# Producing the rounded high half of the expert weights with casting GpSimd DMAs instead of ScalarE copies

A Trainium2 kernel in raw Bass, reviewed for correctness before it was run.

## The reference

~~~python
import numpy as np
import jax
import jax.numpy as jnp
def _softmax(x, axis=-1):
    return jax.nn.softmax(x, axis=axis)
def _gelu(x):
    return jax.nn.gelu(x, approximate=True)
def _silu(x):
    return jax.nn.silu(x)
def _sigmoid(x):
    return jax.nn.sigmoid(x)
def _layernorm(x, axis=-1, eps=1e-05):
    m = jnp.mean(x, axis=axis, keepdims=True)
    v = jnp.var(x, axis=axis, keepdims=True)
    return (x - m) / jnp.sqrt(v + eps)
def _scatter_add(tgt, idx, src, axis=0):
    return tgt.at[idx].add(src)
def _segment_sum(src, seg, n):
    return jax.ops.segment_sum(src, seg, n)
kernel_name = 'mk_adj_ffn_d1_adj_r2_c44228'
def setup_inputs(seed: int=0):
    np.random.seed(seed)
    _w = jnp.asarray
    def _rec_inputs():
        import jax
        import jax.numpy as jnp
        _gk = jax.random.key(seed)
        x = -0.0001546 + 1 * jax.random.normal(jax.random.fold_in(_gk, 1), (128, 128, 128), jnp.float32)
        _a = jax.random.bernoulli(jax.random.fold_in(_gk, 2), 0.125, (128, 128))
        _a = jnp.logical_or(_a, jnp.swapaxes(_a, -1, -2))
        _a = jnp.logical_or(_a, jnp.eye(128, dtype=bool))
        _af = _a.astype(jnp.float32)
        _af = _af * jax.random.uniform(jax.random.fold_in(_gk, 3), (128, 128), jnp.float32, 0.05, 0.999927)
        adj = _af
        return (x, adj)
    x, adj = _rec_inputs()
    def _L0_gnn_setup():
        import jax, jax.numpy as jnp
        import numpy as np
        B, N, D = (2048, 128, 128)
        key = jax.random.key(seed)
        ks = jax.random.split(key, 6)
        return {'label': jax.random.normal(ks[0], (B, N, D), dtype=jnp.float32), 'adj_in': jax.random.uniform(ks[1], (N, N), dtype=jnp.float32), 'adj_out': jax.random.uniform(ks[2], (N, N), dtype=jnp.float32), 'edge_bias': jnp.zeros((N, D), dtype=jnp.float32), 'gate_weight': jax.random.normal(ks[3], (D, 1), dtype=jnp.float32) * (6.0 / (D + 1)) ** 0.5, 'bias_gate': jnp.zeros((N, 1), dtype=jnp.float32), 'out_edge_bias': jnp.zeros((N, D), dtype=jnp.float32), 'out_gate_weight': jax.random.normal(ks[4], (D, 1), dtype=jnp.float32) * (6.0 / (D + 1)) ** 0.5, 'out_bias_gate': jnp.zeros((N, 1), dtype=jnp.float32), 'loop_gate': jax.random.normal(ks[5], (D, 1), dtype=jnp.float32) * (6.0 / (D + 1)) ** 0.5}
    _L0_gnn_all = _L0_gnn_setup()
    _L0_gnn_in = {k: v for k, v in _L0_gnn_all.items() if k in ('edge_bias', 'gate_weight', 'bias_gate', 'out_edge_bias', 'out_gate_weight', 'out_bias_gate', 'loop_gate')}
    del _L0_gnn_all
    def _L0_ffn_setup():
        import jax, jax.numpy as jnp
        import numpy as np
        TOP_K = 2
        key = jax.random.key(seed)
        ks = jax.random.split(key, 4)
        B, L, D, H, E = (8, 2048, 128, 512, 8)
        s = 0.02
        return {'x': jax.random.normal(ks[0], (B, L, D), jnp.float32), 'Wg': jax.random.normal(ks[1], (D, E), jnp.float32) * s, 'bg': jnp.zeros((E,), jnp.float32), 'W1': jax.random.normal(ks[2], (E, D, H), jnp.float32) * s, 'b1': jnp.zeros((E, H), jnp.float32), 'W2': jax.random.normal(ks[3], (E, H, D), jnp.float32) * s, 'b2': jnp.zeros((E, D), jnp.float32)}
    _L0_ffn_all = _L0_ffn_setup()
    _L0_ffn_in = {k: v for k, v in _L0_ffn_all.items() if k in ('Wg', 'bg', 'W1', 'b1', 'W2', 'b2')}
    del _L0_ffn_all
    return {'x': x, 'adj': adj, 'L0_gnn_edge_bias': _L0_gnn_in['edge_bias'], 'L0_gnn_gate_weight': _L0_gnn_in['gate_weight'], 'L0_gnn_bias_gate': _L0_gnn_in['bias_gate'], 'L0_gnn_out_edge_bias': _L0_gnn_in['out_edge_bias'], 'L0_gnn_out_gate_weight': _L0_gnn_in['out_gate_weight'], 'L0_gnn_out_bias_gate': _L0_gnn_in['out_bias_gate'], 'L0_gnn_loop_gate': _L0_gnn_in['loop_gate'], 'L0_ffn_Wg': _L0_ffn_in['Wg'], 'L0_ffn_bg': _L0_ffn_in['bg'], 'L0_ffn_W1': _L0_ffn_in['W1'], 'L0_ffn_b1': _L0_ffn_in['b1'], 'L0_ffn_W2': _L0_ffn_in['W2'], 'L0_ffn_b2': _L0_ffn_in['b2']}
def reference(x, adj, L0_gnn_edge_bias, L0_gnn_gate_weight, L0_gnn_bias_gate, L0_gnn_out_edge_bias, L0_gnn_out_gate_weight, L0_gnn_out_bias_gate, L0_gnn_loop_gate, L0_ffn_Wg, L0_ffn_bg, L0_ffn_W1, L0_ffn_b1, L0_ffn_W2, L0_ffn_b2):
    import jax
    import jax.numpy as jnp
    def _L0_gnn_ref(label, adj_in, adj_out, edge_bias, gate_weight, bias_gate, out_edge_bias, out_gate_weight, out_bias_gate, loop_gate):
        import jax, jax.numpy as jnp
        import numpy as np
        B, N, D = (2048, 128, 128)
        h = label
        origin = jax.lax.stop_gradient(jnp.where(adj_in <= 0, adj_in, 1.0))
        h_in = jnp.einsum('mn,bnd->bmd', origin * adj_in, h)
        in_gate = jnp.einsum('bnd,do->bno', h, gate_weight) + bias_gate
        msg_in = (h_in + edge_bias) * jax.nn.sigmoid(in_gate)
        h_out = jnp.einsum('mn,bnd->bmd', origin.T * adj_out, h)
        out_gate = jnp.einsum('bnd,do->bno', h, out_gate_weight) + out_bias_gate
        msg_out = (h_out + out_edge_bias) * jax.nn.sigmoid(out_gate)
        lp_gate = jnp.einsum('bnd,do->bno', h, loop_gate)
        msg_loop = h * jax.nn.sigmoid(lp_gate)
        return jax.nn.relu(msg_in + msg_out + msg_loop)
    def _L0_ffn_ref(x, Wg, bg, W1, b1, W2, b2):
        import jax, jax.numpy as jnp
        import numpy as np
        TOP_K = 2
        B, L, D = x.shape
        E = W1.shape[0]
        xf = x.reshape(-1, D)
        gate_logits = xf @ Wg + bg
        top_w, top_i = jax.lax.top_k(gate_logits, TOP_K)
        top_w = jax.nn.softmax(top_w, axis=-1)
        w_dense = jnp.sum(jax.nn.one_hot(top_i, E, dtype=xf.dtype) * top_w[..., None], axis=1)
        out = jnp.zeros_like(xf)
        for e in range(E):
            h = jax.nn.gelu(xf @ W1[e] + b1[e], approximate=False)
            out = out + w_dense[:, e:e + 1] * (h @ W2[e] + b2[e])
        return out.reshape(B, L, D)
    x = x + _L0_gnn_ref(_layernorm(x, axis=-1), adj, adj, L0_gnn_edge_bias, L0_gnn_gate_weight, L0_gnn_bias_gate, L0_gnn_out_edge_bias, L0_gnn_out_gate_weight, L0_gnn_out_bias_gate, L0_gnn_loop_gate)
    x = x + _L0_ffn_ref(_layernorm(x, axis=-1), L0_ffn_Wg, L0_ffn_bg, L0_ffn_W1, L0_ffn_b1, L0_ffn_W2, L0_ffn_b2)
    return x
_drawn_inputs = setup_inputs
def setup_inputs(seed=0):
    import zlib
    import numpy as np
    out = dict(_drawn_inputs(seed))
    spreads = {'L0_gnn_edge_bias': (0.0, 0.555),
     'L0_gnn_bias_gate': (0.0, 0.628),
     'L0_gnn_out_edge_bias': (0.0, 0.557),
     'L0_gnn_out_bias_gate': (0.0, 0.628),
     'L0_ffn_bg': (0.0, 0.554),
     'L0_ffn_b1': (0.0, 0.8),
     'L0_ffn_b2': (0.0, 0.351)}
    factors = {'L0_ffn_W1': 4.59, 'L0_ffn_W2': 4.187}
    for name, (base, spread) in spreads.items():
        noise = np.random.default_rng([zlib.crc32(name.encode()), seed]).standard_normal(out[name].shape)
        drawn = base * np.exp(spread * noise) if base else spread * noise
        out[name] = jnp.asarray(drawn.astype(out[name].dtype))
    for name, factor in factors.items():
        out[name] = (out[name] * factor).astype(out[name].dtype)
    return out
~~~

## The kernel before

This version passed the check below.

Parts that the change does not touch are left out, as marked.

~~~python
from contextlib import ExitStack
import concourse.bass as bass
from concourse import mybir
F32 = mybir.dt.float32
F32R = mybir.dt.float32r
BF16 = mybir.dt.bfloat16
I32 = mybir.dt.int32
U32 = mybir.dt.uint32
ALU = mybir.AluOpType
ACT = mybir.ActivationFunctionType
AX_X = mybir.AxisListType.X
P = 128
G = 8
E = 8
EPS = 1e-5
RSQRT_SEED = float(0x5F3759DF)
TILE = 256
BLK = TILE // P
ROW = 2 * P + 4
W_AT, NEXT_AT, TOKEN_AT = 2 * P, 2 * P + 2, 2 * P + 3
PASSES = 2
NREG = PASSES * E
BIG = float(1 << 23)
class Turn:
# ... lines 25 to 35 left out
    def real(self):
        return not isinstance(self.index, int) or 0 <= self.index < self.total
def wait_turn(eng, sem, each, turn, more):
    value = turn.group * (each * turn.unroll) + (each * turn.step + more)
    if not isinstance(value, int) or value > 0:
        eng.wait_ge(sem, value)
def wait_slot(eng, sems, each, turn, more):
# ... lines 43 to 56 left out
def program(nc, x, x_turned, adj, edges, gate_weights, gate_biases, Wg, bg, W1, W2, biases, out):
    N, NB, D = x.shape
    H = W1.shape[2]
    assert N == P and D == P and NB % (4 * G) == 0 and W1.shape[1] == E
    FC = H // P
    CHUNKS = NB // G
    TOKENS = NB * N
    NU = TOKENS // TILE + E - 2
    UNITS = PASSES * NU
    HIGH = (E - 2) * TOKENS
    NROWS = 2 * (E - 1) * TOKENS + TILE
    UA, UT = 4, 16
    WR, BR, GR, AHEAD = 2, 8, 16, 4
    EARLY = [2 * AHEAD, 3 * AHEAD]
    IN, BACK = 3, 4
    LATE = 1
    PART = CHUNKS - 4
    RING = 5
    assert CHUNKS % UA == 0 and E == 8 and NU <= P and 16 * NROWS < 1 << 24
    LAG = 6
    TURNS = CHUNKS + LAG
    CUT = NU // UT
    LOAD_SPANS = [(1, CUT), (CUT + 1, UNITS // UT)]
    def unit_at(k):
        return Turn(k // UT, k % UT, UT, UNITS)
    ALL = 48 * (UNITS // 48 + 1)
# ... lines 83 to 90 left out
    w_dram = nc.dram_tensor("w_split", (E, 2, P, 2 * H), F32).ap()
    rows = nc.dram_tensor("rows", (NROWS, ROW), F32).ap()
    out_rows = out.rearrange("b n d -> (b n) d")
    with ExitStack() as ctx:
        def sb(name, shape, dt=F32):
            return ctx.enter_context(nc.sbuf_tensor(name, list(shape), dt))
        def sem(name):
            return ctx.enter_context(nc.semaphore(name))
        bank = ctx.enter_context(nc.psum_tensor("bank", [P, 8, 512], F32))
# ... lines 100 to 179 left out
        b_t = sb("b_t", [P, BR, FC + 1])
        assert GR * BLK == 4 * G and (PART - 1) % RING == 1 and GR == 4 * AHEAD
        got = row[:, 1:5].rearrange("p r (s j) k -> p (r s) j k", j=BLK)
        got_i = got.bitcast(I32)
# ... lines 184 to 189 left out
        y_t = sb("y_t", [P, BACK, TILE])
        assert FC * TILE == 2 * H and WR == 2 and G * ROW >= 4 * H
        w_raw = []
        for held in (row[:, 3], row[:, 4]):
            w_raw += [held.rearrange("p g k -> p (g k)")[:, 2 * H * k:2 * H * (k + 1)] for k in range(2)]
        w_raw += [act_f[:, k].rearrange("p c m -> p (c m)") for k in range(2)]
        w_raw = [held.rearrange("p (e h) -> p e h", e=2) for held in w_raw] + [w_in[:, k] for k in range(2)]
        w_hi = [w_up[:, k] for k in range(E // 2)] + [held[:, k] for held in (w1_t, w2_t) for k in range(WR)]
        zero = ends_rep[:].rearrange("p i k t -> p (i k t)")[:, 0:ROW]
        ps_t = bank[:, 0:2, :].rearrange("p k (g m) -> p k g m", g=4)
# ... lines 200 to 216 left out
            return bank[:, bank_of_rows(t.index), 0:TILE]
        s_const = sem("pool_constants")
        s_iota = sem("iota_copies")
        s_small = sem("small_inputs_loaded")
        s_adjin = sem("adj_loaded")
        s_blank = sem("first_rows_of_regions_cleared")
        s_adjt = sem("adj_transposed")
        s_adjc = sem("adj_transposed_copied")
        s_adj = sem("adj_matrices_ready")
        s_x = [sem(f"x_loaded{i}") for i in range(4)]
        s_norms = sem("norms_ready")
        s_h = sem("h_ready")
        s_xt_in = [sem(f"turned_x_loaded{i}") for i in range(2)]
        s_mean = sem("means_of_gate_weights_in_psum")
        s_centred = sem("gate_weights_centred")
        s_gate = sem("gates_in_psum")
        s_gnorm = sem("gates_scaled")
        s_pin = sem("inner_products_in_psum")
        s_prod = sem("products_in_psum")
        s_oread = sem("outer_products_read")
        s_sig = sem("sigmoids_ready")
        s_tin = sem("t_in_ready")
        s_tout = sem("t_out_added")
        s_loop = sem("loop_terms_ready")
        s_x1 = sem("x1_ready")
        s_h2 = sem("h2_ready")
        s_h2t_ps = sem("h2T_in_psum")
        s_h2t = sem("h2T_copied")
        s_logit = sem("logits_in_psum")
        s_lsum = sem("logits_read")
        s_margin = sem("margins_ready")
        s_rw = sem("row_weights_ready")
        s_hot = sem("counts_of_chunk_ready")
        s_rank = sem("ranks_in_psum")
        s_rread = sem("ranks_read")
        s_slot = sem("rows_placed")
        s_row = [sem(f"row_scattered{i}") for i in range(4)]
        s_late = [sem(f"late_row_scattered{i}") for i in range(CHUNKS - PART)]
        s_land = sem("late_chunks_landed")
        s_dve = sem("dve_own")
        s_pool = sem("pool_own")
        s_tot = sem("totals_in_psum")
        s_ends = sem("ends_of_units_ready")
        s_ends_ps = sem("ends_on_all_partitions")
        s_part = sem("part_of_counts_ready")
        s_code = sem("unit_codes_ready")
        s_tab_ps = sem("unit_codes_transposed")
        s_tab = sem("unit_table_ready")
        s_pre = sem("first_weights_loaded")
        s_wl = [sem(f"w_staged{i}") for i in range(E)]
        s_whi = sem("w_hi_ready")
        s_wlo = sem("w_lo_ready")
        s_ws = sem("w_split_stored")
        s_wlo_out = sem("w_lo_of_row_slots_stored")
        s_w1 = [sem(f"first_layer_of_slot{i}") for i in range(WR)]
        s_w2 = [sem(f"second_layer_of_slot{i}") for i in range(WR)]
        s_bt = [sem(f"biases_of_slot{i}") for i in range(BR)]
        s_got = [sem(f"unit_rows_loaded{i}") for i in range(GR)]
        s_xt = sem("unit_transposed")
        s_inhi = sem("unit_hi")
        s_inlo = sem("unit_lo")
        s_mm1 = sem("hidden_in_psum")
        s_act = sem("gelu_done")
        s_hhi = sem("hidden_hi")
        s_hlo = sem("hidden_lo")
        s_mm2 = sem("expert_out_in_psum")
        s_y = sem("expert_out_copied")
        s_o = sem("outputs_transposed")
        s_done = sem("unit_summed")
        s_out = [sem(f"unit_rows_scattered{i}") for i in range(GR)]
        s_landed = sem("first_pass_units_landed")
        N_CONST = 19
        block = ctx.enter_context(nc.Block())
        @block.sync
        def _(sp):
            def load_x(t):
                if t.real:
                    wait_turn(sp, s_x1, 1, t.back(4), 1)
                    b = t.index * G
                    sp.dma_start(xs[:, t.slot(4)], x[:, bass.ds(b, G), :]).then_inc(s_x[t.slot(4)], 16)
                    wait_turn(sp, s_gate, 1, t, -1)
                    sp.dma_start(x_t[:, t.slot(2)], x_turned[:, bass.ds(b, G), :]).then_inc(s_xt_in[t.slot(2)], 16)
            def load_w(k):
                layer, e = k // (E // 2), 2 * (k % (E // 2))
                sp.dma_start(w_raw[k], (W1, W2)[layer][:, e:e + 2, :]).then_inc(s_wl[k], 16)
            def split_at(k):
                layer, e = k // (E // 2), 2 * (k % (E // 2))
                return w_dram[e:e + 2, layer].rearrange("e p h -> p e h")
            def store_hi(k):
                sp.wait_ge(s_whi, k + 1)
                sp.dma_start(split_at(k)[:, :, 0:H], w_hi[k].bitcast(F32)).then_inc(s_ws, 16)
            def store_lo(k):
                sp.wait_ge(s_wlo, k + 1)
                sp.dma_start(split_at(k)[:, :, H:2 * H], w_raw[k]).then_inc(s_wlo_out if k < 4 else s_ws, 16)
            def chunk_of(k):
                return Turn(k // UA, k % UA, UA, CHUNKS)
            def clear(first, until):
                for c in range(first, until):
                    sp.dma_start(rows[c * TOKENS:c * TOKENS + TILE].rearrange("(p j) k -> p j k", j=BLK),
                                 zero.unsqueeze(1).to_broadcast([P, BLK, ROW])).then_inc(s_blank, 16)
            load_x(chunk_of(0))
            sp.dma_start(adj_s[:], adj).then_inc(s_adjin, 16)
            load_x(chunk_of(1))
            for k in range(2):
                load_w(k)
            load_x(chunk_of(2))
            for k in range(2, 4):
                load_w(k)
            load_x(chunk_of(3))
            for k in range(4, E):
                load_w(k)
            load_x(chunk_of(4))
            for k in range(4):
                store_lo(k)
            load_x(chunk_of(5))
            clear(0, 7)
            load_x(chunk_of(6))
            clear(7, 2 * (E - 1))
            load_x(chunk_of(7))
            for k in range(4):
                store_hi(k)
            load_x(chunk_of(8))
            for k in range(4, E):
                store_lo(k)
            load_x(chunk_of(9))
            for k in range(4, E):
                store_hi(k)
            for k in range(10, CHUNKS):
                load_x(chunk_of(k))
            sp.wait_ge(s_ws, 16 * (2 * E - 4))
            sp.wait_ge(s_wlo_out, 16 * 4)
            for k in range(WR):
                for layer, dst in enumerate((w1_t, w2_t)):
                    sp.dma_start(dst[:, k].bitcast(F32).rearrange("p k h -> p (k h)"), w_dram[0, layer]).then_inc(s_pre, 16)
            sp.wait_ge(s_blank, 16 * 2 * (E - 1))
            sp.wait_ge(s_pre, 16 * 2 * WR)
            sp.wait_ge(s_tab, 1)
            MOST = 16 * (NROWS - 2 * TILE) + 2 * E - 1
            def entries(column, first, n, most, least=0):
                _, values = nc.values_load_multi_w_load_instructions(
                    table[column:column + 1, bass.ds(first, n)], engines=[mybir.EngineType.SP], min_val=least, max_val=most,
                    skip_runtime_bounds_check_because="VectorE makes the table's entries from counts that lie in these bounds")
                return values
            def codes(first, n):
                k = int(not isinstance(first, int) or first >= NU)
                return entries(k, first - k * NU, n, MOST)
            def rows_in(t, both):
                if t.real:
                    at = sp.snap(both >> 4, min_val=0, max_val=NROWS - TILE)
                    g = t.slot(GR)
                    wait_slot(sp, s_out, 16 * BLK, t, 0)
                    sp.dma_start(got[:, g].rearrange("p j k -> p (j k)"),
                                 rows[bass.ds(at, TILE)].rearrange("(p j) k -> p (j k)", j=BLK)).then_inc(s_got[g], 16)
            def layer_in(t, code_, layer):
                if t.real:
                    held, new = sp.snap(code_ & 8, min_val=0, max_val=8), sp.snap(code_ & 7, min_val=0, max_val=E - 1)
                    k = t.slot(WR)
                    dst, sems = ((w1_t, s_w1), (w2_t, s_w2))[layer]
                    sp.to_reg(new)
                    with sp.If_ne(sp.to_reg(held), 8):
                        if layer == 0:
                            wait_turn(sp, s_mm1, 2, t, 2 - 2 * WR)
                        else:
                            wait_turn(sp, s_mm2, 1, t, 1 - WR)
                        sp.dma_start(dst[:, k].bitcast(F32).rearrange("p k h -> p (k h)"),
                                     w_dram[bass.ds(new, 1), layer].rearrange("a p h -> (a p) h")).then_inc(sems[k], 16)
                    with sp.Else():
                        wait_slot(sp, sems, 16, t, 0)
                        sp.sem_inc(sems[k], 16)
            def biases_in(t, code_):
                if t.real:
                    new = sp.snap(code_ & 7, min_val=0, max_val=E - 1)
                    k = t.slot(BR)
                    wait_turn(sp, s_y, 1, t, 1 - BR)
                    sp.dma_start(b_t[:, k], biases[bass.ds(new, 1)].rearrange("a p k -> (a p) k")).then_inc(s_bt[k], 16)
            def step(t, now, then, rows_too=True):
                if then is not None:
                    layer_in(t.on(1), then, 0)
                    biases_in(t.on(1), then)
# ... lines 396 to 406 left out
                    sp.wait_ge(s_land, least[k] & 7)
                for k in range(AHEAD):
                    ready(k)
                    rows_in(unit_at(k), early[k])
                now = codes(0, until + 1)
                layer_in(unit_at(0), now[0], 0)
                biases_in(unit_at(0), now[0])
                for k in range(until):
                    step(unit_at(k), now[k], now[k + 1], rows_too=False)
                    if k + AHEAD < EARLY[0]:
                        ready(k + AHEAD)
                    elif k + AHEAD == EARLY[0]:
                        sp.wait_ge(s_land, CHUNKS - PART + 1)
                    rows_in(unit_at(k + AHEAD), now[k])
            def second_pass(until):
                early = entries(PASSES + 1, 0, AHEAD, MOST)
                needs = entries(2 * PASSES, 0, EARLY[1], NU + 1, 1)
                for k in range(AHEAD):
                    sp.wait_ge(s_landed, needs[k] & 127)
                    rows_in(unit_at(NU + k), early[k])
                now = codes(NU, until - NU + 1)
                layer_in(unit_at(NU), now[0], 0)
                biases_in(unit_at(NU), now[0])
                for k in range(until - NU):
                    step(unit_at(NU + k), now[k], now[k + 1], rows_too=False)
                    if k + AHEAD < EARLY[1]:
                        sp.wait_ge(s_landed, needs[k + AHEAD] & 127)
                    else:
                        sp.wait_ge(s_landed, NU + 1)
                    rows_in(unit_at(NU + k + AHEAD), now[k])
            def group(g, k):
                now = entries(k, g * UT - k * NU, UT + 1, MOST)
                for i in range(UT):
                    step(Turn(g, i, UT, UNITS), now[i], now[i + 1])
            def written_out(first, until):
                n = min(until + 1, (first // NU + 1) * NU) - first
                now = codes(first, n)
                for k in range(first, until):
                    i = k - first
                    step(unit_at(k), now[i], now[i + 1] if i + 1 < n else None, rows_too=k + AHEAD < NU or k >= NU)
            first_pass(LOAD_SPANS[0][0] * UT)
            with sp.Fori(*LOAD_SPANS[0]) as g:
                group(g, 0)
            written_out(LOAD_SPANS[0][1] * UT, NU)
            second_pass(LOAD_SPANS[1][0] * UT)
            with sp.Fori(*LOAD_SPANS[1]) as g:
                group(g, 1)
            written_out(LOAD_SPANS[1][1] * UT, UNITS)
            for i in range(GR):
                sp.wait_ge(s_out[i], 16 * BLK * ((UNITS + GR - 1 - i) // GR))
        @block.gpsimd
        def _(pool):
            own = Own(pool, s_pool)
            pool.memset(ident[:], 0.0).then_inc(s_const, 1)
            pool.memset(ones_b[:], 1.0).then_inc(s_const, 1)
            pool.memset(keep[:], 1.0).then_inc(s_const, 1)
            pool.memset(mean_m[:], 1.0 / D).then_inc(s_const, 1)
            pool.memset(zero, 0.0).then_inc(s_const, 1)
            pool.memset(keep_c[:], 1.0).then_inc(s_const, 1)
            pool.memset(region[:], 0.0).then_inc(s_const, 1)
            pool.memset(code[:], 0.0).then_inc(s_const, 1)
            pool.iota(iota_i[:], pattern=[[1, E]], base=0, channel_multiplier=0).then_inc(s_const, 1)
            pool.iota(node_i[:], pattern=[[0, 1]], base=0, channel_multiplier=1).then_inc(s_const, 1)
            pool.iota(token_of[:], pattern=[[N, NB]], base=0, channel_multiplier=1).then_inc(s_const, 1)
            pool.iota(slot_i[:], pattern=[[1, BLK]], base=0, channel_multiplier=BLK).then_inc(s_const, 1)
            for k in range(PASSES):
                pool.memset(start_f[:, k:k + 1], float(k * HIGH - TOKENS) + 7 / 16).then_inc(s_const, 1)
            pool.wait_ge(s_const, 14)
            pool.affine_select(out=ident[:], in_=ident[:], pattern=[[-1, P]], compare_op=ALU.not_equal,
                               fill=1.0, base=0, channel_multiplier=1).then_inc(s_const, 1)
            pool.affine_select(out=before[:], in_=ones_b[:], pattern=[[1, P]], compare_op=ALU.is_gt,
                               fill=0.0, base=0, channel_multiplier=-1).then_inc(s_const, 1)
            pool.memset(keep[:, :, 0:1], 0.0).then_inc(s_const, 1)
            pool.memset(keep_c[:, :, 0:1], 0.0).then_inc(s_const, 1)
            for e in range(1, E):
                own(pool.memset(region[0:1, e, :], float(e * TOKENS)))
                own(pool.memset(region[0:1, E + e, :], float(HIGH + e * TOKENS)))
            own.sync()
            pool.memset(iota_i[:, 0:1], 0).then_inc(s_const, 1)
            def scatter_rows(t):
                if t.real:
                    wait_turn(pool, s_slot, 1, t, 1)
                    wait_turn(pool, s_rw, 1, t, 1)
                    r = t.index % RING
                    landing = s_row[t.index % 4] if t.index < PART else s_late[t.index - PART]
                    for b in range(G):
                        pool.indirect_dma_start(out=rows, out_offset=bass.IndirectOffsetOnAxis(ap=slot_low[:, r, b:b + 1], axis=0),
                                                in_=row[:, r, b, :], in_offset=None, bounds_check=NROWS - 1,
                                                oob_is_err=False).then_inc(landing, 16)
            def split_lo(k):
                pool.wait_ge(s_whi, k + 1)
                for e in range(2):
                    last = pool.tensor_tensor(w_raw[k][:, e].bitcast(F32R), w_raw[k][:, e], w_hi[k][:, e].bitcast(F32), ALU.subtract)
                last.then_inc(s_wlo, 1)
            for k in range(E):
                split_lo(k)
            pool.sem_inc(s_landed, 1)
            pool.sem_inc(s_land, 1)
            pool.wait_ge(s_blank, 16 * 2 * (E - 1))
            for k in range(CHUNKS + 1):
                scatter_rows(Turn(k // UA, k % UA, UA, CHUNKS))
                if k > PART:
                    pool.wait_ge(s_late[k - 1 - PART], 16 * G)
                    pool.sem_inc(s_land, 1)
            def landed(t):
                wait_slot(pool, s_out, 16 * BLK, t, 16 * BLK)
                pool.sem_inc(s_landed, 1)
            def scatter(t):
                second = t.index >= NU
                if not second and t.back(3).real:
                    landed(t.back(3))
                if t.index == NU:
                    for k in (3, 2, 1):
                        landed(t.back(k))
                wait_turn(pool, s_done, 1, t, 1)
                g = t.slot(GR)
                for j in range(BLK):
                    at = bass.IndirectOffsetOnAxis(ap=to_row[:, g, j:j + 1], axis=0)
                    if second:
                        pool.indirect_dma_start(out=out_rows, out_offset=at, in_=got[:, g, j, P:2 * P], in_offset=None,
                                                bounds_check=TOKENS - 1, oob_is_err=False).then_inc(s_out[g], 16)
                    else:
                        pool.indirect_dma_start(out=rows, out_offset=at, in_=got[:, g, j, :], in_offset=None,
                                                bounds_check=NROWS - 1, oob_is_err=False).then_inc(s_out[g], 16)
            for k in range(UNITS):
                scatter(unit(k))
        @block.scalar
        def _(act):
            act.dma_start(gate_w[:], gate_weights).then_inc(s_small, 16)
            act.dma_start(eb[:], edges).then_inc(s_small, 16)
            act.dma_start(gate_b[:], gate_biases).then_inc(s_small, 16)
            act.dma_start(wg_s[:], Wg).then_inc(s_small, 16)
            act.dma_start(bg_s[:], bg.partition_broadcast(P)).then_inc(s_small, 16)
            def split_hi(k):
                act.wait_ge(s_wl[k], 16)
                for e in range(2):
                    last = act.activation(w_hi[k][:, e], w_raw[k][:, e], ACT.Copy)
                last.then_inc(s_whi, 1)
            def gates(t):
                if t.real:
                    if isinstance(t.index, int) and t.index == 0:
                        act.wait_ge(s_small, 16 * 5)
                    wait_turn(act, s_gnorm, 1, t, 1)
                    wait_turn(act, s_tout, 2, t, -2)
                    for k in range(3):
                        bias = gate_b[:, k:k + 1] if k < 2 else 0.0
                        last = act.activation(sig[:, t.slot(2), k, :], gate[:, k, :], ACT.Sigmoid, bias=bias)
                    last.then_inc(s_sig, 1)
            def times_in(t, halves):
                if t.real:
                    wait_turn(act, s_sig, 1, t, 1)
                    for k in halves:
                        wait_turn(act, s_pin, 2, t, k + 1)
                        wait_turn(act, s_oread, 2, t, k - 1)
                        for b in range(4 * k, 4 * k + 4):
                            last = act.activation(t_in[:, b, :], ps_in[:, k, b % 4, :], ACT.Copy, scale=sig[:, t.slot(2), 0, b:b + 1])
                        last.then_inc(s_tin, 1)
            def loop_terms(t, k):
                if t.real:
                    wait_turn(act, s_tout, 2, t, k - 1)
                    for b in range(4 * k, 4 * k + 4):
                        last = act.activation(t_loop[:, b, :], hs[:, t.slot(2), b, :], ACT.Copy, scale=sig[:, t.slot(2), 2, b:b + 1])
                    last.then_inc(s_loop, 1)
            def norm1(t, turn_):
                if t.real:
                    wait_turn(act, s_norms, 1, turn_, 0)
                    wait_turn(act, s_prod, 2, t, -2)
                    wait_turn(act, s_tout, 2, t, -2)
                    for b in range(G):
                        last = act.activation(hs[:, t.slot(2), b, :], xs[:, t.slot(4), b, :], ACT.Identity,
                                              scale=rstd[:, 0, b:b + 1], bias=shift[:, 0, b:b + 1])
                        if b % 4 == 3:
                            last.then_inc(s_h, 1)
            def norm2(t, turn_):
                if t.real:
                    wait_turn(act, s_norms, 1, turn_, 0)
                    for b in range(G):
                        last = act.activation(row[:, t.index % RING, b, 0:P], row[:, t.index % RING, b, P:2 * P], ACT.Identity,
                                              scale=rstd[:, 1, b:b + 1], bias=shift[:, 1, b:b + 1])
                        if b % 4 == 3:
                            last.then_inc(s_h2, 1)
            def copy_t(t, s_from, s_done_, dst, s_free):
                if t.real:
                    wait_turn(act, s_free, 1, t, 0)
                    for k in range(2):
                        wait_turn(act, s_from, 2, t, k + 1)
                        act.activation(dst[:, 4 * k:4 * k + 4, :], ps_t[:, k], ACT.Copy).then_inc(s_done_, 1)
            def row_weights(t):
                if t.real:
                    wait_turn(act, s_margin, 1, t, 1)
                    act.activation(row[:, t.index % RING, :, W_AT], margin[:], ACT.Sigmoid)
                    act.activation(row[:, t.index % RING, :, W_AT + 1], margin[:], ACT.Sigmoid, scale=-1.0).then_inc(s_rw, 1)
            def turn(t):
                norm1(t.back(1), t)
                gates(t.back(1))
                times_in(t.back(2), [1])
                loop_terms(t.back(2), 0)
                norm2(t.back(4), t)
                loop_terms(t.back(2), 1)
                times_in(t.back(1), [0])
                copy_t(t.back(4), s_h2t_ps, s_h2t, h2T, s_logit)
                row_weights(t.back(5))
                if isinstance(t.index, int) and 1 <= t.index <= 4:
                    for k in range(2 * t.index - 2, 2 * t.index):
                        split_hi(k)
            act.wait_ge(s_const, N_CONST)
            act.activation(warm[:], start_f[:], ACT.Sigmoid)
            act.activation(ident_r[:], ident[:], ACT.Copy).then_inc(s_adj, 1)
            for k in range(TURNS):
                turn(Turn(k // UA, k % UA, UA, CHUNKS))
            act.activation(warm[:], start_f[:], ACT.Gelu)
            def tile_hi(t):
                wait_turn(act, s_xt, 1, t, 1)
                act.activation(in_hi[:, t.slot(IN)], ps_x(t), ACT.Copy).then_inc(s_inhi, 1)
            def gelu(t):
                s, w = t.slot(2), t.slot(BR)
                wait_turn(act, s_hlo, 1, t, -1)
                wait_slot(act, s_bt, 16, t, 16)
                for half in range(2):
                    wait_turn(act, s_mm1, 2, t, half + 1)
                    for i in range(2):
                        c = 2 * half + i
                        last = act.activation(act_f[:, s, c, :], ps_h(t, half)[:, i, :], ACT.Gelu, bias=b_t[:, w, c:c + 1])
                    last.then_inc(s_act, 1)
            def copy_y(t):
                w = t.slot(BR)
                wait_turn(act, s_mm2, 1, t, 1)
                wait_turn(act, s_o, 1, t, 1 - BACK)
                act.activation(y_t[:, t.slot(BACK), :], ps_y(t), ACT.Identity, bias=b_t[:, w, FC:FC + 1]).then_inc(s_y, 1)
            for p in range(PASSES):
                units = of_pass(p)
                for k in units[:IN]:
                    tile_hi(unit(k))
                for k in units:
                    gelu(unit(k))
                    if k - LATE - 1 in units:
                        copy_y(unit(k - LATE - 1))
                    if k + IN in units:
                        tile_hi(unit(k + IN))
                for k in units[-LATE - 1:]:
                    copy_y(unit(k))
        @block.vector
        def _(dve):
            own = Own(dve, s_dve)
            dve.wait_ge(s_const, N_CONST)
            dve.tensor_copy(iota_f[:], iota_i[:]).then_inc(s_iota, 1)
            dve.tensor_copy(node_f[:, 0:1], node_i[:]).then_inc(s_iota, 1)
            dve.tensor_scalar(node_f[:, 1:2], node_i[:], float(AHEAD), None, ALU.add).then_inc(s_iota, 1)
            dve.tensor_scalar(node_f[:, 2:3], node_i[:], -float(WR), None, ALU.add).then_inc(s_iota, 1)
            dve.tensor_copy(slot_f[:], slot_i[:]).then_inc(s_iota, 1)
            def matrices():
                dve.wait_ge(s_adjc, 1)
                own(dve.scalar_tensor_tensor(out=tmp_m[:, 1, :], in0=adj_s[:], scalar=0.0, in1=adj_s[:], op0=ALU.is_le, op1=ALU.mult))
                own.sync()
                own(dve.scalar_tensor_tensor(out=tmp_m[:, 0, :], in0=adj_t[:], scalar=0.0, in1=adj_t[:], op0=ALU.is_le, op1=ALU.mult))
                own.sync()
                own(dve.scalar_tensor_tensor(out=adj_out[:], in0=adj_s[:], scalar=0.0, in1=tmp_m[:, 1, :], op0=ALU.is_gt, op1=ALU.add))
                own(dve.scalar_tensor_tensor(out=adj_in[:], in0=adj_t[:], scalar=0.0, in1=tmp_m[:, 0, :], op0=ALU.is_gt, op1=ALU.add))
                own.sync()
                own(dve.tensor_tensor(tmp_m[:, 0, :], adj_in[:], adj_t[:], ALU.mult))
                own(dve.tensor_tensor(tmp_m[:, 1, :], adj_out[:], adj_t[:], ALU.mult))
                own.sync()
                dve.tensor_copy(adj_in[:], tmp_m[:, 0, :]).then_inc(s_adj, 1)
                dve.tensor_copy(adj_out[:], tmp_m[:, 1, :]).then_inc(s_adj, 1)
                dve.wait_ge(s_small, 16 * 5)
                for k in range(2):
                    src = eb[:, k, :].unsqueeze(1).to_broadcast([P, 4, P])
                    own(dve.tensor_copy(eb_hi[:, k], src))
                    own.sync()
                    dve.tensor_tensor(eb_lo[:, k], src, eb_hi[:, k].bitcast(F32), ALU.subtract).then_inc(s_adj, 1)
            def centre():
                dve.wait_ge(s_mean, 1)
                dve.tensor_tensor(gate_wc[:], gate_w[:], ps_mean, ALU.subtract).then_inc(s_centred, 1)
            def place_ranks(t):
                if t.real:
                    wait_turn(dve, s_rank, 1, t, 1)
                    dve.tensor_tensor(ranked[:], ps_rank, hot[:, :, 1:G + 1], ALU.mult).then_inc(s_rread, 1)
            def place_rows(t):
                if t.real:
                    dve.tensor_copy(row_i[:, t.index % RING, :, TOKEN_AT], token_of[:, bass.ds(t.index * G, G)])
                    by_pass = ranked[:].rearrange("p (k e) g -> p k g e", e=E)
                    wait_turn(dve, s_rread, 1, t, 1)
                    with nc.allow_low_precision(reason="whole numbers, one of them not zero"):
                        dve.tensor_reduce(slot_low[:, t.index % RING, :], by_pass[:, 0], AX_X, ALU.add)
                        dve.tensor_reduce(row_i[:, t.index % RING, :, NEXT_AT], by_pass[:, 1], AX_X, ALU.add).then_inc(s_slot, 1)
            def turn(t, before_):
                one, mid, two, rt_, pl = t, t.back(2), t.back(3), t.back(5), t.back(LAG)
                norms = one.real or two.real
                own.sync(before_)
                if t.index < CHUNKS + 4:
                    wait_turn(dve, s_norms, 1, t, 0)
                def sums(kind, src, b):
                    return dve.bn_stats(stats[:, kind, b:b + 2, :].rearrange("p g k -> p (g k)"),
                                        src[:, b:b + 2].rearrange("p g d -> p d g"))
# ... lines 701 to 726 left out
                def times_out(b):
                    if mid.real:
                        if b % 4 == 0:
                            wait_turn(dve, s_prod, 2, mid, b // 4 + 1)
                            wait_turn(dve, s_tin, 2, mid, b // 4 + 1)
                        if two.real and b == 0:
                            wait_turn(dve, s_x1, 1, two, 1)
                        ins = dve.scalar_tensor_tensor(out=t_sum[:, b, :], in0=ps_out[:, b // 4, b % 4, :],
# ... lines 735 to 953 left out
            def sum_up(t):
                g, second = t.slot(GR), int(t.index >= NU)
                wait_turn(dve, s_o, 1, t, 1)
                at = TOKEN_AT if second else NEXT_AT
# ... lines 958 to 978 left out
        def _(pe):
# ... lines 980 to 991 left out
            def product(t, k, dst, w, e, s_free, s_dst):
                if t.real:
                    wait_turn(pe, s_h, 2, t, k + 1)
                    if isinstance(t.index, int) and t.index == 0:
                        pe.wait_ge(s_adj, 5)
                    wait_turn(pe, s_free, 2, t, k - 1)
# ... lines 998 to 1129 left out
def laid_out(x, adj, L0_gnn_edge_bias, L0_gnn_gate_weight, L0_gnn_bias_gate, L0_gnn_out_edge_bias, L0_gnn_out_gate_weight,
             L0_gnn_out_bias_gate, L0_gnn_loop_gate, L0_ffn_Wg, L0_ffn_bg, L0_ffn_W1, L0_ffn_b1, L0_ffn_W2, L0_ffn_b2):
    import numpy as np
    x, W1, W2 = (np.asarray(a) for a in (x, L0_ffn_W1, L0_ffn_W2))
    E_, D, H = W1.shape
    b1 = np.asarray(L0_ffn_b1).reshape(E_, H // P, P).transpose(0, 2, 1)
    return {
# ... lines 1137 to 1143 left out
        "bg": L0_ffn_bg,
        "W1": W1.transpose(1, 0, 2),
        "W2": W2.reshape(E_, H // P, P, D).transpose(2, 0, 1, 3).reshape(P, E_, H),
        "biases": np.concatenate([b1, np.asarray(L0_ffn_b2)[:, :, None]], axis=2),
    }
def kernel(**inputs):
# ... lines 1150 to 1155 left out
    for name, a in laid_out(**inputs).items():
        a = _np.ascontiguousarray(a)
        arrays[f"in_{name}_dram"] = a
        args.append(nc.dram_tensor(f"in_{name}_dram", a.shape, _mybir.dt.from_np(a.dtype), kind="ExternalInput").ap())
    shape = inputs["x"].shape
    args.append(nc.dram_tensor("out_0_dram", shape, _mybir.dt.float32, kind="ExternalOutput").ap())
# ... lines 1162 to 1165 left out
~~~

## The change

The first layer and second layer weights are split into a float32r high part and a low remainder before the expert passes. This change takes the high part off ScalarE, which is busy in the chunk pipeline: GpSimd now issues a casting DMA from `W1`/`W2` in DRAM straight into `w_hi[k]`. The cast for pair `k` is issued before the subtraction for pair `k - 1`, so that the transfer overlaps with GpSimd's arithmetic. `s_whi` now counts DMA completions, so its waits are scaled by 16.

~~~diff
--- before.py
+++ after.py
@@ -302,9 +302,9 @@
             def split_at(k):
                 layer, e = k // (E // 2), 2 * (k % (E // 2))
                 return w_dram[e:e + 2, layer].rearrange("e p h -> p e h")
             def store_hi(k):
-                sp.wait_ge(s_whi, k + 1)
+                sp.wait_ge(s_whi, 16 * (k + 1))
                 sp.dma_start(split_at(k)[:, :, 0:H], w_hi[k].bitcast(F32)).then_inc(s_ws, 16)
             def store_lo(k):
                 sp.wait_ge(s_wlo, k + 1)
                 sp.dma_start(split_at(k)[:, :, H:2 * H], w_raw[k]).then_inc(s_wlo_out if k < 4 else s_ws, 16)
@@ -492,15 +492,22 @@
                     for b in range(G):
                         pool.indirect_dma_start(out=rows, out_offset=bass.IndirectOffsetOnAxis(ap=slot_low[:, r, b:b + 1], axis=0),
                                                 in_=row[:, r, b, :], in_offset=None, bounds_check=NROWS - 1,
                                                 oob_is_err=False).then_inc(landing, 16)
+            def cast_hi(k):
+                layer, e = k // (E // 2), 2 * (k % (E // 2))
+                pool.wait_ge(s_wl[k], 16)
+                pool.dma_start(w_hi[k], (W1, W2)[layer][:, e:e + 2, :]).then_inc(s_whi, 16)
             def split_lo(k):
-                pool.wait_ge(s_whi, k + 1)
+                pool.wait_ge(s_whi, 16 * (k + 1))
                 for e in range(2):
                     last = pool.tensor_tensor(w_raw[k][:, e].bitcast(F32R), w_raw[k][:, e], w_hi[k][:, e].bitcast(F32), ALU.subtract)
                 last.then_inc(s_wlo, 1)
             for k in range(E):
-                split_lo(k)
+                cast_hi(k)
+                if k > 0:
+                    split_lo(k - 1)
+            split_lo(E - 1)
             pool.sem_inc(s_landed, 1)
             pool.sem_inc(s_land, 1)
             pool.wait_ge(s_blank, 16 * 2 * (E - 1))
             for k in range(CHUNKS + 1):
@@ -536,13 +543,8 @@
             act.dma_start(eb[:], edges).then_inc(s_small, 16)
             act.dma_start(gate_b[:], gate_biases).then_inc(s_small, 16)
             act.dma_start(wg_s[:], Wg).then_inc(s_small, 16)
             act.dma_start(bg_s[:], bg.partition_broadcast(P)).then_inc(s_small, 16)
-            def split_hi(k):
-                act.wait_ge(s_wl[k], 16)
-                for e in range(2):
-                    last = act.activation(w_hi[k][:, e], w_raw[k][:, e], ACT.Copy)
-                last.then_inc(s_whi, 1)
             def gates(t):
                 if t.real:
                     if isinstance(t.index, int) and t.index == 0:
                         act.wait_ge(s_small, 16 * 5)
@@ -605,11 +607,8 @@
                 loop_terms(t.back(2), 1)
                 times_in(t.back(1), [0])
                 copy_t(t.back(4), s_h2t_ps, s_h2t, h2T, s_logit)
                 row_weights(t.back(5))
-                if isinstance(t.index, int) and 1 <= t.index <= 4:
-                    for k in range(2 * t.index - 2, 2 * t.index):
-                        split_hi(k)
             act.wait_ge(s_const, N_CONST)
             act.activation(warm[:], start_f[:], ACT.Sigmoid)
             act.activation(ident_r[:], ident[:], ACT.Copy).then_inc(s_adj, 1)
             for k in range(TURNS):
~~~

## The check

The check is the build for the chip, then a run in the instruction-level simulator with its race detector on. The run must end, and the outputs must be finite and agree with the reference within bounds. The ways it can end:

A. it passes
B. a data race: two accesses to the same memory (SBUF, PSUM or DRAM) that nothing orders, a PSUM bank conflict among them
C. a semaphore race: a wait that different increments can meet, or an increment or clear that is not ordered with a wait and can change what the wait sees
D. deadlock or hang: instructions wait on each other for ever, whether the build finds the cycle, the simulator stops, or the run times out
E. NaN or inf turns up in an output or on the way
F. wrong values: finite, but they differ from the reference by more than the check allows
G. a read of memory that was never written or still holds another tile's data, or an access out of bounds
H. the build refuses the kernel: no space, an operand or instruction that the hardware rules do not allow, or a check of the builder such as low-precision accumulation
I. the chip stops the program with an error

## The review, before the run

**Who writes and reads `w_hi[k]`.** The writer is now `pool.dma_start(w_hi[k], ...).then_inc(s_whi, 16)`. The readers are `split_lo(k)` on GpSimd and `store_hi(k)` on SP, and both wait `s_whi >= 16 * (k + 1)`. Total increments are 8 × 16 = 128 and the last wait is 128, so the totals match and no wait starves.

**Intermediate values of `s_whi`.** This is the place that deserves the least trust. GpSimd's order is now:

- wait `s_wl[0]`, start cast 0
- wait `s_wl[1]`, start cast 1
- wait `s_whi >= 16`, subtract pair 0
- start cast 2, wait `s_whi >= 32`, and so on

Nothing between cast 0 and cast 1 waits for cast 0. `s_wl[1]` only says that SP's raw load of pair 1 has landed. Each cast moves 128 × 2 × 512 × 4 bytes = 512 KiB, so the two are in flight together on one semaphore.

The Trainium skill's page "DMA: Bandwidth & Descriptors" says that each of a DMA's 16 engines posts its own +1, that DMAs on one queue are not ordered at completion, and that two DMAs in flight on one semaphore can fill each other's count. For example, 9 increments from cast 0 and 7 from cast 1 meet `s_whi >= 16` while 7 engines of cast 0 have not landed. `split_lo(0)` would then read `w_hi[0]` too early.

The pattern repeats for every `k` up to 6. Only the final wait at 128 is unambiguous. SP's `store_hi(k)` for `k` below 7 has the same fault, since SP has no other ordering against later casts.

Under the old code one engine incremented `s_whi` by 1 in program order, so level `k + 1` meant exactly pairs 0 to `k`. Scaling by 16 does not carry that over.

The rest of the kernel avoids this case:

- `s_wl` has one semaphore per load.
- `s_wlo_out` is split from `s_ws` so that each is awaited at its full total.
- `s_late` has one semaphore per chunk.
- `layer_in` waits before its `sem_inc`.
- Shared counts such as `s_small`, `s_blank` and `s_pre` are awaited only at their totals.

**Legality of the cast.** The source is float32 and `w_hi[k]` is float32r, since it is read as `.bitcast(F32)`. Casting DMAs belong to the GpSimd queue, and this one is issued there. Shapes agree: `[P, 2, H]` on both sides, with the same `layer` and `e` formula as `load_w`.

**Data hazards around the buffers.**
- `w_raw[k]` loses its ScalarE reader. `split_lo` must still see the raw load, and `cast_hi(k)` waits `s_wl[k]` earlier on GpSimd. Safe.
- `w1_t`/`w2_t` are reloaded only after `s_ws` reaches 16 × 12 and `s_wlo_out` reaches 64. These come after all stores. Safe, given sound `s_whi` waits.
- The row slots lent to `w_raw` are stored through `s_wlo` and `s_wlo_out`, which is unchanged.
- The definition of `w_up` is not shown. Its writes now may come somewhat earlier than before, which is a small remaining doubt.

**Deadlock.** The only wait in `cast_hi` itself is on `s_wl`, which SP fills without needing GpSimd's split, and the `s_whi` waits ahead of a cast are for casts already started. `load_x(3)` and `load_x(4)` depend on the gate and `s_x1` pipeline, in which ScalarE no longer waits on `s_wl`. No cycle is visible.

**Numerics.** The high part should still be rounded to float32r by the cast and the remainder taken from it. If the rounding mode differed, `lo` would absorb the difference.

**Outcome.** The race detector should object to a wait on `s_whi` that increments from two unordered DMAs can meet. The unordered read of `w_hi` is the same fault seen as a data race.

Chances: A 6%, B 9%, C 76%, D 1%, E 1%, F 2%, G 1%, H 4%, I 0%.

Forecast: C

## The result

The version failed with a semaphore race.

~~~text
SemaphoreRace: Pool (I-4320) waits for semaphore $166 w_hi_ready >= 16, which can be met by Pool (I-4316) (incremented it to 16) and also by Pool (I-4318) (incremented it to 32): on hardware the wait may pass after either.
~~~

## The repair

A later version passed the same check. Against the failing version:

~~~diff
--- before.py
+++ after.py
@@ -258,19 +258,19 @@
         s_tot = sem("totals_in_psum")
         s_ends = sem("ends_of_units_ready")
         s_ends_ps = sem("ends_on_all_partitions")
         s_part = sem("part_of_counts_ready")
         s_code = sem("unit_codes_ready")
         s_tab_ps = sem("unit_codes_transposed")
         s_tab = sem("unit_table_ready")
         s_pre = sem("first_weights_loaded")
         s_wl = [sem(f"w_staged{i}") for i in range(E)]
-        s_whi = sem("w_hi_ready")
+        s_whi = [sem(f"w_hi_cast{i}") for i in range(2)]
         s_wlo = sem("w_lo_ready")
         s_ws = sem("w_split_stored")
         s_wlo_out = sem("w_lo_of_row_slots_stored")
         s_w1 = [sem(f"first_layer_of_slot{i}") for i in range(WR)]
         s_w2 = [sem(f"second_layer_of_slot{i}") for i in range(WR)]
         s_bt = [sem(f"biases_of_slot{i}") for i in range(BR)]
         s_got = [sem(f"unit_rows_loaded{i}") for i in range(GR)]
         s_xt = sem("unit_transposed")
         s_inhi = sem("unit_hi")
@@ -297,19 +297,19 @@
                     wait_turn(sp, s_gate, 1, t, -1)
                     sp.dma_start(x_t[:, t.slot(2)], x_turned[:, bass.ds(b, G), :]).then_inc(s_xt_in[t.slot(2)], 16)
             def load_w(k):
                 layer, e = k // (E // 2), 2 * (k % (E // 2))
                 sp.dma_start(w_raw[k], (W1, W2)[layer][:, e:e + 2, :]).then_inc(s_wl[k], 16)
             def split_at(k):
                 layer, e = k // (E // 2), 2 * (k % (E // 2))
                 return w_dram[e:e + 2, layer].rearrange("e p h -> p e h")
             def store_hi(k):
-                sp.wait_ge(s_whi, 16 * (k + 1))
+                sp.wait_ge(s_whi[k % 2], 16 * (k // 2 + 1))
                 sp.dma_start(split_at(k)[:, :, 0:H], w_hi[k].bitcast(F32)).then_inc(s_ws, 16)
             def store_lo(k):
                 sp.wait_ge(s_wlo, k + 1)
                 sp.dma_start(split_at(k)[:, :, H:2 * H], w_raw[k]).then_inc(s_wlo_out if k < 4 else s_ws, 16)
             def chunk_of(k):
                 return Turn(k // UA, k % UA, UA, CHUNKS)
             def clear(first, until):
                 for c in range(first, until):
                     sp.dma_start(rows[c * TOKENS:c * TOKENS + TILE].rearrange("(p j) k -> p j k", j=BLK),
@@ -490,21 +490,21 @@
                     r = t.index % RING
                     landing = s_row[t.index % 4] if t.index < PART else s_late[t.index - PART]
                     for b in range(G):
                         pool.indirect_dma_start(out=rows, out_offset=bass.IndirectOffsetOnAxis(ap=slot_low[:, r, b:b + 1], axis=0),
                                                 in_=row[:, r, b, :], in_offset=None, bounds_check=NROWS - 1,
                                                 oob_is_err=False).then_inc(landing, 16)
             def cast_hi(k):
                 layer, e = k // (E // 2), 2 * (k % (E // 2))
                 pool.wait_ge(s_wl[k], 16)
-                pool.dma_start(w_hi[k], (W1, W2)[layer][:, e:e + 2, :]).then_inc(s_whi, 16)
+                pool.dma_start(w_hi[k], (W1, W2)[layer][:, e:e + 2, :]).then_inc(s_whi[k % 2], 16)
             def split_lo(k):
-                pool.wait_ge(s_whi, 16 * (k + 1))
+                pool.wait_ge(s_whi[k % 2], 16 * (k // 2 + 1))
                 for e in range(2):
                     last = pool.tensor_tensor(w_raw[k][:, e].bitcast(F32R), w_raw[k][:, e], w_hi[k][:, e].bitcast(F32), ALU.subtract)
                 last.then_inc(s_wlo, 1)
             for k in range(E):
                 cast_hi(k)
                 if k > 0:
                     split_lo(k - 1)
             split_lo(E - 1)
             pool.sem_inc(s_landed, 1)
~~~

## Why

**The fault.** Eight casting DMAs share one semaphore, and a wait meant for one cast is placed while the next is already in flight. The lines are `pool.dma_start(w_hi[k], (W1, W2)[layer][:, e:e + 2, :]).then_inc(s_whi, 16)` and `pool.wait_ge(s_whi, 16 * (k + 1))`, together with the loop that runs `cast_hi(k)` before `split_lo(k - 1)`.

**Order on GpSimd.**
1. It waits for `s_wl[0]` and starts cast 0.
2. It waits for `s_wl[1]` and starts cast 1. That wait says only that SP's raw load of pair 1 landed; it says nothing of cast 0.
3. `split_lo(0)` waits for `s_whi >= 16`.

At step 3 both casts may be unfinished, and each adds 16 in total. Nothing says that the first 16 belong to cast 0.

The only Pool wait on this semaphore for 16 is the one in `split_lo(0)`, so that is the waiter I-4320. The increments to 16 and to 32 come from the first two casts, I-4316 and I-4318. This is the tool's complaint: the wait "can be met by" either.

The same holds for `split_lo(1)` to `split_lo(6)`, because cast k + 1 is always started before the wait for cast k. Only the wait for 128, the sum of all eight casts, is unambiguous.

In the version before, ScalarE raised `s_whi` by 1 per pair from activations in program order, so level k + 1 meant pairs 0 to k. Scaling the level by 16 does not carry that meaning over to DMAs.

**The repair.** `s_whi` becomes two semaphores, chosen by `k % 2`, and the wait becomes `16 * (k // 2 + 1)`.
- `s_whi[0]` serves casts 0, 2, 4 and 6, awaited at 16, 32, 48 and 64.
- `s_whi[1]` serves casts 1, 3, 5 and 7, awaited at the same levels.

Pool's order is cast k + 1, `split_lo(k)`, cast k + 2. Cast k + 2 uses the same semaphore as cast k, and Pool issues it only after `split_lo(k)` has waited for all of cast k. No two casts on one semaphore are ever in flight together, so each level can be reached by one cast only. This is a cure and not a silencing, and cast k + 1 may still run beside the subtraction of pair k.

The declaration, the `cast_hi` line and the `split_lo` line are the cure. The `store_hi` line has to follow the new names and counts, but it is not what makes SP safe. SP reaches `store_hi(0)` only after the four `store_lo` calls have waited up to `s_wlo >= 4`, and `store_hi(4)` only after `s_wlo >= 8`. Those levels come after Pool's own waits for the same casts. Once Pool's waits are sound, SP's are already met.

One semaphore per cast, as `s_wl` has per load, should serve as well (not run).

**Not settled.** The run reports one wait. It does not show whether SP's waits or a data race on `w_hi` would have been reported next, nor whether the simulated values would have differed. It also does not show whether I-4320 is a separate wait or the subtraction that carries it.

## On a chip

Yes, it could do harm: `split_lo` could subtract bytes of `w_hi[k]` that have not landed, and the low half stored to `w_split` would then be wrong with no error raised. This rests on the Trainium skill's page "DMA: Bandwidth & Descriptors", which says that a semaphore shared by two DMAs in flight can be filled by the later one and reports stale partitions seen on trn2. This kernel itself was not run on a chip.

## The review in hindsight

The review was right. The deciding step was listing GpSimd's order and noting that "Nothing between cast 0 and cast 1 waits for cast 0", then comparing that with what each increment of a DMA means. Its contrast with the old single-engine count also holds.

One statement is too broad, and its reason is wrong: "SP's `store_hi(k)` for `k` below 7 has the same fault, since SP has no other ordering against later casts." SP's program has `for k in range(4): store_lo(k)` before the first `store_hi`, and `store_lo(k)` waits for `s_wlo`, which Pool raises only after `split_lo(k)`. SP therefore runs behind Pool's waits. `store_hi(0)` to `store_hi(3)` follow Pool's wait for 64 and inherit its weakness, since cast 4 is already issued by then; `store_hi(4)` to `store_hi(7)` follow the wait for 128, which is unambiguous. SP has no separate fault, and its own `s_whi` waits are already met when it reaches them. Reading the call order on SP would have shown this. The forecast does not depend on it.

## What to carry to other kernels

When a producer changes from engine instructions to DMAs, multiplying the wait levels by 16 is not enough: check whether a second DMA on the same semaphore can be in flight when an intermediate level is awaited. If work is issued one step ahead, use as many semaphores as there are transfers in flight, and confirm that each semaphore's next transfer is issued only after the wait for its previous one. A level equal to the sum of all increments that the semaphore ever gets cannot be met while one of them is missing; check every lower level for that ordering.
